# A change to a kernel

A Trainium2 kernel in raw Bass. Each change is traced through the code before it is run; then its result is given, and at the end why.

## The inputs

From the reference program:

~~~python
kernel_name = 'mk_cond_resid_d4_seqx_r4_4c448d'
~~~

The reference program's inputs, by name, type and shape:

~~~text
x: float32 [4, 512, 256]
itok_B_0_8: int32 [4]
itok_B_0_7: int32 [4]
itok_B_0_2: int32 [4]
L0_cond_W1: float32 [10, 256, 64]
L0_cond_b1: float32 [10, 64]
L0_cond_W2: float32 [10, 64, 256]
L0_cond_b2: float32 [10, 256]
L0_cond_gamma: float32 [10, 256]
L0_cond_beta: float32 [10, 256]
L1_cond_weight: float32 [8, 256, 256]
L1_cond_bias: float32 [8, 256]
L2_cond_expert_wi: float32 [4, 256, 1024]
L2_cond_expert_wo: float32 [4, 1024, 256]
L2_cond_share_wi: float32 [3, 256, 1024]
L2_cond_share_wo: float32 [3, 1024, 256]
L2_cond_gate_vecs: float32 [3, 4]
L2_cond_gate_w1: float32 [1024, 256]
L2_cond_gate_w2: float32 [256, 4]
L3_cond_W1: float32 [256, 64]
L3_cond_b1: float32 [64]
L3_cond_v: float32 [64]
~~~

## The kernel

This version passes the check below. Parts that the changes do not touch are left out, as marked.

~~~python
from contextlib import ExitStack
import concourse.bass as bass
from concourse import mybir
ALU = mybir.AluOpType
ACT = mybir.ActivationFunctionType
AX = mybir.AxisListType
F32 = mybir.dt.float32
F32R = mybir.dt.float32r
BF16 = mybir.dt.bfloat16
I32 = mybir.dt.int32
P = 128
NEG = -1e30
LN_EPS = 1e-5
GATE_TEMP = 0.1
class Steps:
    def __init__(self, sem, names, first=0):
        self.sem, self.names, self.first = sem, names.split(), first
    def at(self, i, name):
        return i * len(self.names) + (self.names.index(name) + 1 - self.first * len(self.names))
# ... lines 20 to 25 left out
):
    B, S, D = x.shape
    KD = D // P
    R = S // P
    A = L0_W1.shape[2]
    F = L2_share_wi.shape[2]
    CH = F // P
    NETS = 2 + L2_share_wi.shape[0]
    NG = NETS - 1
# ... lines 35 to 48 left out
    HB = 3
# ... lines 50 to 61 left out
    with ExitStack() as ctx:
        def sb(name, shape, dt=F32):
            return ctx.enter_context(nc.sbuf_tensor(name, shape, dt))
        def psum(name, shape):
            return ctx.enter_context(nc.psum_tensor(name, shape, F32))
        def sem(name):
            return ctx.enter_context(nc.semaphore(name))
        def f32(ap):
            return ap.bitcast(F32)
        ident = sb("ident", [P, P])
        ones = sb("ones", [P, P])
        ones_r = sb("ones_r", [P, P], F32R)
        G = 32
# ... lines 75 to 101 left out
        w1 = sb("w1", [P, KD, A])
# ... lines 103 to 115 left out
        xbT = sb("xbT", [P, KD, S])
# ... lines 117 to 119 left out
        norm = sb("norm", [P, R, D])
# ... lines 121 to 140 left out
        hid_hi = sb("hid_hi", [P, HB, S], F32R)
        hid_lo = sb("hid_lo", [P, HB, S], F32R)
# ... lines 143 to 148 left out
        gate_h = subj_w[:, :, 0:P]
# ... lines 150 to 159 left out
        score_col = sb("score_col", [P, R])
        prefix_max = sb("prefix_max", [P, S + 1])
        suffix_max = sb("suffix_max", [P, S + 1])
        max_row = sb("max_row", [P, S])
        x3_rows = sb("x3_rows", [P, R, D])
        VW = D + 2
        val_hi = sb("val_hi", [P, R, VW], F32R)
        val_lo = sb("val_lo", [P, R, VW], F32R)
        mask = sb("mask", [P, P], BF16)
        shut = sb("shut", [P, R])
# ... lines 170 to 176 stand in the diff
        neg_top = sb("neg_top", [P, R])
        tile_sums_T = sb("tile_sums_T", [P, KD, R])
        tile_exp_sum = sb("tile_exp_sum", [P, R])
        tile_row = sb("tile_row", [P, R])
        tile_pick = sb("tile_pick", [P, R])
        tile_den = sb("tile_den", [P, 2])
        sum_columns = sb("sum_columns", [P, KD, P])
        edge_diag = sb("edge_diag", [P, S // 2])
        q_sign = sb("q_sign", [P, R])
        q_back = sb("q_back", [P, R])
        q_own = sb("q_own", [P, R])
        q_neg = sb("q_neg", [P, R])
        end_top = sb("end_top", [P, 1])
        end_sel = sb("end_sel", [P, R])
        others = sb("others", [P, R])
        other_top = sb("other_top", [P, 1])
        tsum = sb("tsum", [P, VW], F32R)
        values_end = sb("values_end", [P, R, VW])
        zeros = edge_diag[:, 0:S // 2].bitcast(BF16)
# ... lines 196 to 198 left out
        wgt = sb("wgt", [P, 2, S])
        wgt_st = sb("wgt_st", [P, S], F32R)
        prob = sb("prob", [P, 2, S])
# ... lines 202 to 204 left out
        den = sb("den", [P, R])
        rden = sb("rden", [P, R])
        den_late = sb("den_late", [P, R])
        rden_late = sb("rden_late", [P, R])
        out_rows = sb("out_rows", [P, R, D])
# ... lines 210 to 215 left out
        ps_hid = psum("ps_hid", [P, HB, S])
        ps_net = psum("ps_net", [P, 3, S])
        ps_side = psum("ps_side", [P, 2, S])
# ... lines 219 to 234 left out
        evac_act = Steps(sem("evac_act"), "g0 g1 g2 g3")
        evac_dve = Steps(sem("evac_dve"), "g0 g1 g2 g3")
        a_pe = Steps(sem("a_pe"), "hid adapt0 adapt1 y0 y1", 1)
        a_act = Steps(sem("a_act"), "xhi0 xhi1 hid_below hid_up subj_w_hi x1hi0 x1hi1", 1)
        a_dve = Steps(sem("a_dve"), "w1_hi xT0 xT1 xlo0 xlo1 w2_hi w2_up b2_hi b2_lo subj_wT hid_sum hid_hi hid_lo subj_w_lo sum0 sum1 stats sums mean var_eps "
                                    "norm turn0 turn1 xb0 xb1 x1T0 x1T1 x1lo0 x1lo1 x2T0 x2T1", 1)
        a_pool = Steps(sem("a_pool"), "w1_lo w2_lo rstd", 1)
        p_pe = Steps(sem("p_pe"), "xT0 xT1 hid0 adapt0 adapt1 hid1 adapt2 adapt3 subj_wT normT0 normT1 y0 y1")
        p_act = Steps(sem("p_act"), "xT0 xT1 hid0 xb0 hid1 xb1 norm0 subj_wT norm1")
        p_dve = Steps(sem("p_dve"), "stats0 sum1 stats1 aggr0 var_eps0 stats2 norm0 sum3 stats3 aggr1 var_eps1 x1T00 x1T01 norm1 x1T10 x1T11")
        p_pool = Steps(sem("p_pool"), "rstd0 shift0 rstd1 shift1")
        gate_sum = Steps(sem("gate_added"), "g0k0 g0k1 g1k0 g1k1 g2k0 g2k1 g3k0 g3k1")
        c_pe = Steps(sem("c_pe"), "gate_row att score_row tsum out0 out1 out2 out3")
        c_act = Steps(sem("c_act"), "gate_exp x3hi0 x3hi1 att_below att tile_exp wgt exp tsum_hi")
# ... lines 249 to 266 stand in the diff
            return (ps_hid[:, 2], ps_net[:, 1])[h][:, 0:P]
        def tsum_bank(final):
            return ps_net[:, 0, 0:VW] if final else ps_side[:, 0, 0:D]
        def tile_cols(t):
            return slice(t * P, (t + 1) * P)
        def pair_to_split(q, last):
            if last and q >= SLOTS - CH - 1:
                return PAIRS - 2 + q - (SLOTS - CH - 1) if q <= SLOTS - CH else None
            return q // 2 + AHEAD - 1 if q % 2 == 0 else None
        def split_by_vector(b, p):
            return b == B - 1 and p >= PAIRS - 2
# ... lines 278 to 284 left out
        def rows_half(h):
            return slice(h * HS, (h + 1) * HS)
        def chunks(q, last):
            if not (last and q >= SLOTS - CH):
                return [(q // 2, q % 2, slice(0, S), slice(0, S))]
            pair, rows = PAIRS - CH // 2 + q % (CH // 2), rows_half(int(q > HALF0_END))
            return [(pair, 0, rows, rows_half(0)), (pair, 1, rows, rows_half(1))]
        LATE = B - 2
        last_values = values_end[:]
        def par_of(i):
            return par[:, i * NPAR:(i + 1) * NPAR]
        def expert_weight(b, net):
            return par[:, b * NPAR + net:b * NPAR + net + 1]
        def out_bank(t, mode):
# ... lines 299 to 305 stand in the diff
        def side_by_side(weights):
            return weights[:, :, 0:A], weights[:, :, A:2 * A]
        def set_bias_row(v, dve, here, done):
            one = slice(ONE_HI, ONE_HI + 1)
            done(v.tensor_copy(w2_lo[one], b2[one]))
            here("b2_hi")
            done(v.tensor_tensor(w2_lo[ONE_LO:ONE_LO + 1], b2[one], f32(w2_lo[one]), ALU.subtract))
        def store_rows(queue, i, tiles, src):
            queue.dma_start(out[bass.ds(i, 1), tiles.start * P:tiles.stop * P].rearrange("o (r p) d -> p (o r) d", p=P),
                         src[:, tiles]).then_inc(out_stored, 16)
        @block.sync
        def _(sp):
            lang_row, subj_row, type_row = (a.rearrange("(o b) -> o b", o=1) for a in (lang_id, subj_id, type_id))
            def load_blocks(dst, src, sem):
                for k in range(KD):
                    for a in range(P // BK):
                        cols, part = slice(k * P + a * BK, k * P + (a + 1) * BK), slice(a * BK, (a + 1) * BK)
                        sp.dma_start(dst[part, k].rearrange("p (c e) -> p c e", e=BK),
                                     src[:, :, cols].rearrange("o (c j) e -> j (o c) e", j=BK)).then_inc(sem, 16)
            def place_rows(i):
                sp.wait_ge(c_dve.sem, c_dve.at(i, "row_blocks"))
                for a in range(P // BK):
                    for c in range(P // BK):
                        src = row_blocks[a * BK:(a + 1) * BK].rearrange("p (n s) -> p n s", s=P)[:, :, c * BK:(c + 1) * BK]
                        dst = x3_rows[c * BK:(c + 1) * BK].rearrange("p r (k d) -> p (r k) d", d=P)[:, :, a * BK:(a + 1) * BK]
                        sp.dma_start(dst, src).then_inc(rows_in, 16)
            def load_x(i):
                load_blocks(x_blocks, x[bass.ds(i, 1)], blocks_in)
                sp.dma_start(x_rows[:], x[bass.ds(i, 1)].rearrange("o (r p) d -> p (o r) d", p=P)).then_inc(x_in, 16)
            def load_params(i):
                lang = sp.value_load(lang_row[0:1, bass.ds(i, 1)], min_val=0, max_val=L0_W1.shape[0] - 1)
                la = bass.ds(lang, 1)
                with nc.allow_non_contiguous_dma(reason="a few vectors, one element to a partition"):
                    sp.dma_start(w1[:], L0_W1[la].rearrange("o (k p) a -> p (o k) a", p=P)).then_inc(w1_in, 16)
                    sp.dma_start(b1[:], L0_b1[la].rearrange("o a -> a o")).then_inc(b1_in, 16)
                    sp.dma_start(b2[ONE_HI:ONE_HI + 1], L0_b2[la]).then_inc(b2_in, 16)
                    sp.dma_start(w2[:], L0_W2[la].rearrange("o a d -> (o a) d")).then_inc(w2_in, 16)
                    sp.dma_start(beta[:], L0_beta[la].rearrange("o (k p) -> p (o k)", p=P)).then_inc(beta_in, 16)
                    sp.dma_start(gamma[:], L0_gamma[la].rearrange("o (k p) -> p (o k)", p=P)).then_inc(gamma_in, 16)
            def load_subject(i):
# ... lines 346 to 349 left out
                with nc.allow_non_contiguous_dma(reason="one element to a partition"):
                    sp.dma_start(subj_b[:], L1_bias[su].rearrange("o (k p) -> p (o k)", p=P)).then_inc(subj_b_in, 16)
            def load_resident():
                sp.dma_start(type_bc_i[:], type_id.rearrange("(o b) -> o b", o=1).to_broadcast([P, B])).then_inc(types_in, 16)
                sp.dma_start(gate_vecs[:], L2_gate_vecs.rearrange("(o t) e -> o (t e)", o=1).to_broadcast([P, NT * NE])).then_inc(small_in, 16)
                with nc.allow_non_contiguous_dma(reason="two vectors, one element to a partition"):
                    sp.dma_start(att_b[0:A], L3_b1.rearrange("(a o) -> a o", o=1)).then_inc(small_in, 16)
# ... lines 357 to 360 left out
            def load_gate():
# ... lines 362 to 364 left out
                sp.dma_start(gate_w1[:], L2_gate_w1.rearrange("(c p) d -> p c d", p=P)).then_inc(gate_in, 16)
            def load_half(b, h, kind):
                slot, net, part = h % 2, NET_AT[h // 2], h % 2
                if not (isinstance(b, int) and b == 0 and h < 2):
                    sp.wait_ge(w_lo_ready, b * PAIRS + HP * (h - 1))
# ... lines 370 to 375 left out
                sp.dma_start(raw_wi[:, slot], wi.rearrange("o (k p) f -> p (o k) f", p=P)).then_inc(raw_in[slot], 16)
                sp.dma_start(raw_wo[:, slot], wo.rearrange("o (c p) d -> p (o c) d", p=P)).then_inc(raw_in[slot], 16)
            def store(i, half):
                sp.wait_ge(c_dve.sem, c_dve.at(i, f"out{2 * half + 1}"))
                store_rows(sp, i, slice(2 * half, 2 * half + 2), out_rows)
            def batch(b, first, last):
                kind = None
                for h in range(HALVES):
                    if h == 2:
                        kind = sp.value_load(type_row[0:1, bass.ds(b, 1)], min_val=0, max_val=NT - 1)
                    if first and h == 1:
                        load_resident()
                        sp.wait_ge(raw_in[0], 32)
# ... lines 389 to 392 left out
                    if h == 3 and not last:
                        sp.wait_ge(x2_lo_ready, KD * (b + 1))
                        load_x(b + 1)
                    if first and 2 <= h < 2 + GATE_COPIES:
                        done = h - 2
                        if done:
                            sp.wait_ge(gate_rows_in, 16 * done)
                        else:
                            sp.wait_ge(gate_row_in, 16 * NG)
                        sp.dma_start(gate_w2_rows[1 << done:2 << done], gate_w2_rows[0:1 << done]).then_inc(gate_rows_in, 16)
# ... lines 403 to 406 left out
                    if h == 6 and not last:
                        load_subject(b + 1)
                    if h == 8 and not first and not last:
                        for half in range(2):
                            store(b - 1, half)
            load_params(0)
            load_subject(0)
            batch(0, True, False)
# ... lines 415 to 425 stand in the diff
        @block.tensor
        def _(pe):
            mm = nc.tensor.matmul
            def product(dst, pairs, before_lo=None, before_last_hi=None):
                for t, (lh, ll, rh, _) in enumerate(pairs):
                    if before_last_hi and t == len(pairs) - 1:
                        pe.wait_ge(*before_last_hi)
                    mm(dst, ll, rh, start=(t == 0), stop=False)
# ... lines 434 to 439 left out
            def product_both(dst, weights, before_lo):
                for k in range(KD):
                    mm(dst, weights[:, k], opT_hi[:, k], start=(k == 0), stop=False)
# ... lines 443 to 467 left out
            def stage_a(slot, i, after_c):
                if slot == A_SLOT["hid"]:
                    if after_c:
                        pe.wait_ge(c_dve.sem, c_dve.at(i - 2, "out3"))
# ... lines 472 to 474 left out
                    product_both(ps_side[:, 0], w1_st, (a_dve.sem, a_dve.at(i, "xlo1"))).then_inc(a_pe.sem, 1)
# ... lines 476 to 480 left out
                            pe.wait_ge(a_dve.sem, a_dve.at(i, "hid_lo"))
# ... lines 482 to 567 left out
            def transpose_rows(t, bank):
                for r in (2 * t, 2 * t + 1):
                    for k in range(KD):
                        c = (r % 2) * D + k * P
                        last = nc.tensor.transpose(bank[:, c:c + P], x3T[:, k, r * P:(r + 1) * P], ident[:])
                return last
# ... lines 574 to 600 left out
            def pooled(tiles, i, mode):
                pe.wait_ge(c_dve.sem, c_dve.at(i, "tsum_lo"))
                for t in tiles:
                    if tiles[0] == 2 and mode == "loop":
# ... lines 605 to 610 left out
                for t in tiles:
                    mm(out_bank(t, mode), wgt_st[:, tile_cols(t)], tsum[:], start=False, stop=True).then_inc(c_pe.sem, 1)
            def last_gates(slot):
                if slot == END_GATE:
                    pe.wait_ge(c_dve.sem, c_dve.at(LATE, "tsum_lo"))
                    pe.wait_ge(gate_sum.sem, gate_sum.at(B - 1, "g3k1"))
                    gate_columns().then_inc(e_pe.sem, 1)
                if slot == END_GATE + 1:
                    pe.wait_ge(e_act.sem, e_act.at(0, "gate_h"))
                    gate_scores().then_inc(e_pe.sem, 1)
            def last_att(h):
                for k in range(KD):
                    pe.wait_ge(e_dve.sem, e_dve.at(0, f"last1{k}" if h else "comb3"))
                    for n in range(2):
                        last = mm(att_bank(h)[n * A:(n + 1) * A], att_w[:, k], x3T[:, k, tile_cols(2 * h + n)],
                                  start=(k == 0), stop=(k == KD - 1), skip_group_check=True)
                last.then_inc(e_pe.sem, 1)
            def last_scores(h):
                pe.wait_ge(e_dve.sem, e_dve.at(0, "v_wide"))
                pe.wait_ge(e_act.sem, e_act.at(0, f"att{h}"))
                for n in range(2):
                    t = 2 * h + n
                    last = mm(end_scores[t * G:(t + 1) * G], att_v_bc[:, n], att_end[:, tile_cols(h)], start=True, stop=True, skip_group_check=True)
                last.then_inc(e_pe.sem, 1)
            def last_attention():
# ... lines 636 to 647 stand in the diff
                last_tile_sums()
# ... lines 649 to 658 stand in the diff
                for t in range(R):
                    last = mm(tsum_bank(True)[t * G:(t + 1) * G], edge_diag[:, t * G:(t + 1) * G], last_values[:, t], start=True, stop=True, skip_group_check=True)
                last.then_inc(e_pe.sem, 1)
            def last_maxima():
                pe.wait_ge(e_dve.sem, e_dve.at(0, "max"))
                for h in range(2):
# ... lines 665 to 682 stand in the diff
                    return
                tiles = chunks(q, halved)
                if len(tiles) == 2 or q % 2 == 0:
                    pe.wait_ge(w_lo_ready, b * PAIRS + tiles[0][0] + 1)
                if not (first and q < HB):
                    pe.wait_ge(hid_lo_ready, b * SLOTS + q - HB + 1)
                for t, (pair, n, rows, cols) in enumerate(tiles):
                    w, c = pair % RING, slice(n * P, (n + 1) * P)
                    dst = ps_hid[:, ring(b, q), cols]
# ... lines 692 to 709 left out
            def second_product_halved(b, q):
                net, tiles, c = NG - 1, chunks(q, True), q % (CH // 2)
# ... lines 712 to 718 left out
                if split_by_vector(b, tiles[0][0]):
                    pe.wait_ge(end_wo_lo_ready, tiles[0][0] - PAIRS + 3)
# ... lines 721 to 771 left out
        def _(act):
            fn = nc.scalar.activation
# ... lines 774 to 784 left out
                    act.wait_ge(a_dve.sem, a_dve.at(i, "hid_hi"))
# ... lines 786 to 793 left out
            def stage_c(slot, i):
# ... lines 795 to 801 left out
                if slot == C_SLOT["att"]:
                    act.wait_ge(c_pe.sem, c_pe.at(i, "att"))
                    fn(attT[:], ps_side[A:P, 0], ACT.Copy).then_inc(c_act.sem, 1)
                if slot == C_SLOT["att"] + 1:
                    act.wait_ge(c_dve.sem, c_dve.at(i, "att_sum"))
                    fn(attT[:], attT[:], ACT.Tanh).then_inc(c_act.sem, 1)
                attention(slot, i, False)
            def attention(slot, i, final):
                if slot == C_SLOT["exp"]:
                    act.wait_ge(c_dve.sem, c_dve.at(i, "max2"))
# ... lines 812 to 830 left out
            def tile_sums_copy(pe_s, act_s, n, dst, final):
                act.wait_ge(pe_s.sem, pe_s.at(n, "tsum"))
                fn(dst, tsum_bank(final), ACT.Copy).then_inc(act_s.sem, 1)
            def gate_hidden():
                act.wait_ge(e_pe.sem, e_pe.at(0, "gate_h"))
                for o in range(KD):
                    last = fn(gate_h[:, o], ps_side[:, 0, o:o + 1].to_broadcast([P, P]), ACT.Relu)
                last.then_inc(e_act.sem, 1)
            def gated(n):
                half = netT[:, n, :, rows_half(1)]
                act.wait_ge(e_dve.sem, e_dve.at(0, "gates"))
                fn(half, half, ACT.Copy, scale=gates[:, GATE_OF[n]:GATE_OF[n] + 1]).then_inc(e_act.sem, 1)
            def last_gates(slot):
                if slot == END_GATE - 1:
                    act.wait_ge(end_row_ready, 1)
                    fn(netT[:, NG - 1, :, 0:HS], ps_net[:, GROUP_BANKS[NG - 1][0]].rearrange("p (k s) -> p k s", k=KD), ACT.Copy).then_inc(e_act.sem, 1)
                    gate_hidden()
                if slot == END_GATE:
                    act.wait_ge(e_dve.sem, e_dve.at(0, "gate_max"))
                    fn(gate_e[:], ps_side[:, 1, 0:NG], ACT.Exp, bias=neg_gmax[:], accum_out=gate_den[:]).then_inc(e_act.sem, 1)
                if slot == END_GATE + 1:
                    gated(1)
            def last_rows():
# ... lines 854 to 872 stand in the diff
                    last.then_inc(e_act.sem, 1)
                def probabilities(h):
                    act.wait_ge(e_dve.sem, e_dve.at(0, f"arg{h}"))
                    for t in (2 * h, 2 * h + 1):
# ... lines 877 to 888 stand in the diff
                if free:
                    act.wait_ge(net_chunk_done, b * SLOTS + 2 * (p - RING) + 2)
                c = slice((p % HP) * 2 * P, (p % HP + 1) * 2 * P)
                fn(wi_hi[:, w], raw_wi[:, half % 2, :, c], ACT.Copy)
                raw, net = raw_wo[:, half % 2, 2 * (p % HP):2 * (p % HP) + 2], NET_AT[half // 2]
                if net < 2:
                    act.wait_ge(mix_ready, 1)
                    fn(wo_hi[:, w], raw, ACT.Copy, scale=expert_weight(b, net))
                    fn(raw, raw, ACT.Copy, scale=expert_weight(b, net)).then_inc(w_hi_ready, 1)
                else:
                    fn(wo_hi[:, w], raw, ACT.Copy).then_inc(w_hi_ready, 1)
            def split_x2(b):
                for k in range(KD):
                    act.wait_ge(a_dve.sem, a_dve.at(b, f"x2T{k}"))
                    fn(x2T_hi[:, k], next_x2T[:, k], ACT.Copy).then_inc(x2_hi_ready, 1)
            def evacuate(b, net):
# ... lines 905 to 907 left out
                fn(netT[:, net, 1], ps_net[:, GROUP_BANKS[net][1]], ACT.Copy).then_inc(evac_act.sem, 1)
            def batch(b, first, last):
                for q in range(SLOTS):
# ... lines 911 to 915 left out
                    fn(hid_hi[:, ring(b, q)], ps_hid[:, ring(b, q)], ACT.Relu).then_inc(hid_hi_ready, 1)
                    if first and q == 1:
                        split_weights(0, AHEAD - 1, False)
                        act.wait_ge(par_step, 2)
                        fn(gate_prob[:], gate_prob[:], ACT.Exp, scale=1.0 / GATE_TEMP).then_inc(par_exp_done, 1)
# ... lines 921 to 999 left out
            act.wait_ge(e_pool.sem, e_pool.at(0, "late3"))
            store_rows(act, LATE, slice(2, 4), norm)
        @block.vector
        def _(dve):
# ... lines 1004 to 1097 left out
            def gate_chain(part, i, final):
                pe_s, act_s, dve_s, n = c_steps(i, final)
                if part == 1:
                    if final:
                        dve.wait_ge(e_pe.sem, e_pe.at(0, "logits"))
                    else:
                        dve.wait_ge(c_dve.sem, c_dve.at(i, "gate_scores"))
                    v.tensor_reduce(neg_gmax[:], ps_side[:, 1, 0:NG] if final else gate_logits[:], AX.X, ALU.max, negate=True).then_inc(dve_s.sem, 1)
                if part == 2:
                    dve.wait_ge(act_s.sem, act_s.at(n, "gate_exp"))
# ... lines 1108 to 1112 left out
            def last_gates(slot):
                if slot == SLOTS - 2 * CH:
                    for q in range(R):
                        part = slice(q * G, (q + 1) * G)
# ... lines 1117 to 1121 left out
                    last.then_inc(e_dve.sem, 1)
                if slot == SLOTS - 2 * CH + 1:
                    dve.wait_ge(e_dve.sem, e_dve.at(0, "q_sign"))
                    v.tensor_scalar(q_back[:], q_sign[:], -1.0, None, ALU.mult)
                    v.tensor_scalar(q_own[:], q_sign[:], 0.0, None, ALU.is_equal).then_inc(e_dve.sem, 1)
                    dve.wait_ge(e_dve.sem, e_dve.at(0, "q_own"))
                    v.scalar_tensor_tensor(out=shut[:], in0=q_sign[:], scalar=par_of(B - 1)[:, 2:3], in1=q_own[:], op0=ALU.is_equal, op1=ALU.max)
                    v.scalar_tensor_tensor(out=q_neg[:], in0=q_back[:], scalar=par_of(B - 1)[:, 2:3], in1=q_own[:],
                                           op0=ALU.is_equal, op1=ALU.max).then_inc(e_dve.sem, 1)
# ... lines 1131 to 1136 stand in the diff
                    v.tensor_copy(v_columns[0:A, 0:1], att_v[0:A])
                    v.tensor_copy(att_b[A:P], att_b[0:A])
                    v.tensor_copy(v_columns[A:P, 1:2], att_v[A:P]).then_inc(e_dve.sem, 1)
                if slot == SLOTS - CH + 2:
                    dve.wait_ge(e_dve.sem, e_dve.at(0, "v_columns"))
                    for n in range(2):
                        last = v.tensor_copy(att_v_bc[:, n], v_columns[:, n:n + 1].to_broadcast([P, G]))
                    last.then_inc(e_dve.sem, 1)
                if slot == END_GATE - 1:
                    last_gate_terms()
                if slot == END_GATE:
                    for part in (1, 2):
                        gate_chain(part, B - 1, True)
                for n in {END_GATE: (0,), END_GATE + 1: (1, 2), END_GATE + 2: (3,)}.get(slot, ()):
                    if n > 0:
                        dve.wait_ge(e_dve.sem, e_dve.at(0, f"comb{n - 1}"))
                    half = x3T[:, :, rows_half(0)]
                    v.scalar_tensor_tensor(out=half, in0=netT[:, n, :, rows_half(0)], scalar=gates[:, GATE_OF[n]:GATE_OF[n] + 1], in1=half,
                                           op0=ALU.mult, op1=ALU.add).then_inc(e_dve.sem, 1)
            def last_gate_terms():
                dve.wait_ge(net_chunk_done, (B - 1) * SLOTS + HALF0_END + 1)
                v.tensor_copy(end_row[:], ps_net[:, GROUP_BANKS[NG - 1][0]].rearrange("p (k s) -> p k s", k=KD)[:, :, 0]).then_inc(end_row_ready, 1)
                dve.wait_ge(end_row_ready, 1)
                for k in range(KD):
                    dve.wait_ge(gate_sum.sem, gate_sum.at(B - 1, f"g{NG - 1}k{k}") - 1)
                    v.scalar_tensor_tensor(out=gate_acc[:], in0=gate_w1[:, GATE_OF[NG - 1] * KD + k], scalar=end_row[:, k:k + 1], in1=gate_acc[:],
                                           op0=ALU.mult, op1=ALU.add).then_inc(gate_sum.sem, 1)
            def last_rows():
                half = x3T[:, :, rows_half(1)]
                dve.wait_ge(e_pool.sem, e_pool.at(0, "comb1"))
                v.scalar_tensor_tensor(out=half, in0=netT[:, NG - 2, :, rows_half(1)],
                                       scalar=gates[:, GATE_OF[NG - 2]:GATE_OF[NG - 2] + 1], in1=half, op0=ALU.mult, op1=ALU.add).then_inc(e_dve.sem, 1)
                dve.wait_ge(e_dve.sem, e_dve.at(0, "mid"))
                dve.wait_ge(net_chunk_done, B * SLOTS)
                for k in range(KD):
                    v.scalar_tensor_tensor(out=half[:, k], in0=ps_net[:, GROUP_BANKS[NG - 1][1], k * HS:(k + 1) * HS],
                                           scalar=gates[:, GATE_OF[NG - 1]:GATE_OF[NG - 1] + 1], in1=half[:, k],
                                           op0=ALU.mult, op1=ALU.add).then_inc(e_dve.sem, 1)
                v.memset(last_values[:, :, D:VW], 1.0).then_inc(e_dve.sem, 1)
            def stage_c(slot, i):
# ... lines 1177 to 1180 left out
                if slot == C_SLOT["gate_split"]:
# ... lines 1182 to 1184 left out
                    v.tensor_tensor(gate_acc_lo[:], gate_acc[:], f32(gate_acc_hi[:]), ALU.subtract).then_inc(c_dve.sem, 1)
# ... lines 1186 to 1235 left out
            def exponents(part, f, row):
                n = (part.stop - part.start) // P
                return v.tensor_tensor(prob[:, f, part].rearrange("p (t j) -> p t j", j=P),
                                       mask[:].rearrange("p (o j) -> p o j", o=1).to_broadcast([P, n, P]),
                                       row.rearrange("p (t j) -> p t j", j=P), ALU.subtract)
# ... lines 1241 to 1243 left out
                def done(ins):
                    ins.then_inc(c_dve.sem, 1)
# ... lines 1246 to 1255 left out
            def tops():
# ... lines 1257 to 1259 left out
            def top(par_c):
# ... lines 1261 to 1265 left out
            def weight_bias(top):
                return v.tensor_scalar(w_bias[:], shut[:], NEG, top[:, 0:1], ALU.mult, ALU.add)
# ... lines 1268 to 1289 left out
            def attention(slot, i, final):
                row, par_c, whole = score_bank, par_of(i), slice(0, S)
# ... lines 1292 to 1299 left out
                if slot == C_SLOT["scores"]:
                    dve.wait_ge(c_pe.sem, c_pe.at(i, "score_row"))
                    diag = prob[:, 0].rearrange("p (t j) -> p t j", j=P)
                    v.tensor_tensor(diag, row.rearrange("p (t j) -> p t j", j=P),
                                    ident[:].rearrange("p (o j) -> p o j", o=1).to_broadcast([P, R, P]), ALU.mult).then_inc(c_dve.sem, 1)
                    here("diag")
                    v.tensor_reduce(score_col[:], diag, AX.X, ALU.add).then_inc(c_dve.sem, 1)
                if slot == C_SLOT["prefix"]:
                    prefix_scan(row, whole, par_c[:, 4:5], NEG).then_inc(c_dve.sem, 1)
                    here("prefix")
                    max_with_prefix(row, whole, par_c).then_inc(c_dve.sem, 1)
                if slot == C_SLOT["suffix"]:
                    suffix_scan(row, whole, par_c[:, 3:4], NEG).then_inc(c_dve.sem, 1)
# ... lines 1313 to 1316 left out
                if slot == C_SLOT["edge"]:
                    here("max2")
                    exponents(whole, 0, max_row[:]).then_inc(c_dve.sem, 1)
                if slot == C_SLOT["exp"]:
                    vector_tile_sums(i)
                if slot == C_SLOT["split"]:
                    dve.wait_ge(c_act.sem, c_act.at(i, "wgt"))
                    v.tensor_copy(wgt_st[:], wgt[:, 0]).then_inc(c_dve.sem, 1)
                    dve.wait_ge(c_act.sem, c_act.at(i, "exp"))
                    v.tensor_copy(prob_hi[:], prob[:, 0]).then_inc(c_dve.sem, 1)
                    here("phi")
                    v.tensor_tensor(prob_lo[:], prob[:, 0], f32(prob_hi[:]), ALU.subtract).then_inc(c_dve.sem, 1)
                if slot == C_SLOT["tsum"]:
                    part = slice(2 * G, 3 * G)
                    v.tensor_tensor(wgt_st[part], wgt[part, 0], f32(wgt_st[part]), ALU.subtract).then_inc(c_dve.sem, 1)
# ... lines 1332 to 1335 left out
            def last_attention():
                par_c = par_of(B - 1)
                def here(name):
                    dve.wait_ge(e_dve.sem, e_dve.at(0, name))
                def done(ins):
                    ins.then_inc(e_dve.sem, 1)
                def late_divisors(half):
                    tiles = (2 * half, 2 * half + 1)
                    dve.wait_ge(c_pe.sem, c_pe.at(LATE, f"out{tiles[1]}"))
                    done(divisors(tiles, "late", par_of(LATE), den_late))
                    here(f"late_den{half}")
                    done(v.reciprocal(rden_late[:, 2 * half:2 * half + 2], den_late[:, 2 * half:2 * half + 2]))
                dve.wait_ge(e_pe.sem, e_pe.at(0, "score1"))
                done(v.tensor_reduce(end_top[:], end_scores, AX.X, ALU.max))
                here("top")
# ... lines 1351 to 1397 stand in the diff
                    last = v.tensor_tensor(den[:, t:t + 1], out_bank(t, mode)[:, D:D + 1], par_c[:, 6 + t:7 + t], ALU.mult)
                return last
            def output(n, i):
                tiles = (2 * n, 2 * n + 1)
                dve.wait_ge(c_pe.sem, c_pe.at(i, f"out{tiles[1]}"))
                divisors(tiles, "loop", par_of(i), den).then_inc(c_dve.sem, 1)
                dve.wait_ge(c_dve.sem, c_dve.at(i, f"den{n}"))
                v.reciprocal(rden[:, 2 * n:2 * n + 2], den[:, 2 * n:2 * n + 2]).then_inc(c_dve.sem, 1)
# ... lines 1406 to 1408 left out
                for t in tiles:
                    v.scalar_tensor_tensor(out=out_rows[:, t], in0=out_bank(t, "loop")[:, 0:D], scalar=rden[:, t:t + 1], in1=x3_rows[:, t],
# ... lines 1411 to 1484 left out
                def done(ins):
                    ins.then_inc(p_dve.sem, 1)
# ... lines 1487 to 1585 left out
            v.memset(edge_diag[:], 0.0).then_inc(zeros_ready, 1)
# ... lines 1587 to 1599 left out
            v.memset(f32(val_lo[:, :, D:VW]), 0.0).then_inc(const_step, 1)
# ... lines 1601 to 1609 left out
        def _(pool):
            g = nc.gpsimd
            def stage_a(slot, i):
                if slot == A_SLOT["w1"] + 1:
                    pool.wait_ge(a_dve.sem, a_dve.at(i, "w1_hi"))
                    g.tensor_tensor(side_by_side(w1_st)[1], w1[:], f32(side_by_side(w1_st)[0]), ALU.subtract).then_inc(a_pool.sem, 1)
                if slot == A_SLOT["w2"]:
                    pool.wait_ge(a_dve.sem, a_dve.at(i, "w2_hi"))
                    g.tensor_tensor(w2_lo[0:A], w2[:], f32(w2_hi[0:A]), ALU.subtract).then_inc(a_pool.sem, 1)
                if slot == A_SLOT["stats"]:
                    pool.wait_ge(a_dve.sem, a_dve.at(i, "var_eps"))
                    g.tensor_tensor(rstd[:], var_eps[:], half_pow[:], ALU.pow).then_inc(a_pool.sem, 1)
            def last_rows():
                pool.wait_ge(base_ready, B)
                half = x3T[:, :, rows_half(1)]
                for n in range(NG - 2):
                    if n > 0:
# ... lines 1627 to 1633 stand in the diff
                w, half = p % RING, p // HP
                pool.wait_ge(w_hi_ready, b * PAIRS + p + 1)
                c = slice((p % HP) * 2 * P, (p % HP + 1) * 2 * P)
                t = slice(2 * (p % HP), 2 * (p % HP) + 2)
                if split_by_vector(b, p):
                    g.tensor_tensor(wi_lo[:, w], raw_wi[:, half % 2, :, c], f32(wi_hi[:, w]), ALU.subtract).then_inc(w_lo_ready, 1)
                    return
                g.tensor_tensor(wi_lo[:, w], raw_wi[:, half % 2, :, c], f32(wi_hi[:, w]), ALU.subtract)
                g.tensor_tensor(wo_lo[:, w], raw_wo[:, half % 2, t], f32(wo_hi[:, w]), ALU.subtract).then_inc(w_lo_ready, 1)
# ... lines 1643 to 1656 left out
            g.memset(ident[:], 0.0).then_inc(const_ready, 1)
# ... lines 1658 to 1670 left out
            g.tensor_tensor(wi_lo[:, 0], raw_wi[:, 0, :, 0:2 * P], f32(wi_hi[:, 0]), ALU.subtract).then_inc(first_wi_lo, 1)
            pool.wait_ge(w_hi_ready, 1)
            g.tensor_tensor(wo_lo[:, 0], raw_wo[:, 0, 0:2], f32(wo_hi[:, 0]), ALU.subtract).then_inc(w_lo_ready, 1)
# ... lines 1674 to 1680 left out
            g.tensor_tensor(side_by_side(att_w_st)[1], att_w[:], f32(side_by_side(att_w_st)[0]), ALU.subtract).then_inc(att_w_ready, 1)
            g.iota(tile_i[:], pattern=[[1, R]], base=0, channel_multiplier=-1)
            g.iota(prob[:, 0, 0:P].bitcast(I32), pattern=[[1, P]], base=0, channel_multiplier=-1).then_inc(const_ready, 1)
# ... lines 1684 to 1715 left out
~~~

## The check

Each version is built for the chip and then run in the instruction-level simulator with its race detector on. The run must end, and the outputs must be finite and agree with the reference within bounds. A version can fail by a data race, a semaphore race, a deadlock, NaN or inf, wrong values, a read of memory that it has not written, or a refusal by the build. The simulator fills memory that was never written with NaN and refuses most reads of bytes that still belong to an earlier tile.

## Change 1, to the kernel above

~~~diff
--- before.py
+++ after.py
@@ -170,7 +170,8 @@
         top_min = sb("top_min", [P, R])
         top_max = sb("top_max", [P, R])
         tile_top = sb("tile_top", [P, R])
-        below_top = sb("below_top", [P, R])
+        below_top = sb("below_top", [P, R, 3])
+        lo_rows = sb("lo_rows", [P, 2])
         own_sel = sb("own_sel", [P, R])
         own_top = sb("own_top", [P, 1])
         w_bias = sb("w_bias", [P, R])
@@ -249,18 +250,21 @@
         c_dve = Steps(sem("c_dve"), "gate_hi gate_lo gate_scores gate_max gate_rec gates comb00 comb10 comb01 comb11 comb02 comb12 comb03 comb13 x3lo0 x3lo1 row_blocks mask "
                                     "att_sum att_hi att_lo diag score_col prefix max1 suffix tops top neg_top sel own bias max2 val_hi val_lo arg sums sum_columns den_hi den_lo "
                                     "wgt_hi phi plo wgt_lo tsum_lo den0 rden0 out0 out1 den1 rden1 out2 out3")
-        e_pe = Steps(sem("e_pe"), "gate_h logits att0 rows0 att1 score0 score1 score_col rows1 tops tsum max0 max1 out2 out3 out0 out1")
-        e_act = Steps(sem("e_act"), "last0 gate_h gate_exp gated0 gated1 att0 rows0 att1 score_col rows1 edge tsum wgt0 wgt1 exp1 exp0 late2 late3")
+        e_pe = Steps(sem("e_pe"), "gate_h logits att0 rows0 att1 rows1 score0 score1 score_col tops tsum max0 max1 out0 out1 out2 out3")
+        e_act = Steps(sem("e_act"), "last0 gate_h gate_exp gated0 gated1 att0 rows0 att1 rows1 score_col edge tsum wgt0 exp0 wgt1 exp1 late1 late2 late3")
         e_dve = Steps(sem("e_dve"), "q_sign q_own q_shut q_neg top_sel mask v_columns v_wide gate_max gate_rec gates comb0 comb1 comb2 comb3 mid last10 last11 ones "
-                                    "top sel prefix suffix max1 max2 bias others below other max late_den0 late_rden0 arg1 arg0 late0 late1 late_den1 late_rden1 "
-                                    "den2 den3 rden1 out2 out3 den0 den1 rden0 out0 out1")
-        e_pool = Steps(sem("e_pool"), "comb0 comb1 late2 late3")
+                                    "top sel prefix suffix others below max1 max2 other max bias late_den0 late_rden0 late0 arg0 arg1 tsum_st w0 late_den1 late_rden1 w1 "
+                                    "den0 den1 rden0 out0 out1 den3 rden1 out2 out3")
+        e_pool = Steps(sem("e_pool"), "comb0 comb1 w_hi0 w_hi1 late1 late2 late3")
         block = ctx.enter_context(nc.Block())
         def c_steps(i, final):
             return (e_pe, e_act, e_dve, 0) if final else (c_pe, c_act, c_dve, i)
         score_bank = ps_side[:, 1]
         end_scores, end_tops = ps_side[:, 1, 0:P], ps_side[:, 0, 0:R]
-        top_sel, tsum_end = xbT[:, 0].rearrange("p (t j) -> p t j", j=P), xbT[:, 1, 0:VW]
+        top_sel = xbT[:, 0].rearrange("p (t j) -> p t j", j=P)
+        w_hi_end, w_end = hid_hi[:, 0], hid_lo[:, 0]
+        tsum_hi_end, tsum_end = hid_hi[:, 1, 0:VW], hid_lo[:, 1, 0:VW]
+        edge_cols = edge_diag[:, 0:P].rearrange("p (t g) -> p t g", g=G)[:, :, 0:3]
         def max_bank(h):
             return ps_side[:, h, 0:HS]
         def att_bank(h):
@@ -299,7 +303,7 @@
             if mode == "late":
                 return (ps_net[:, 1], ps_net[:, 2], ps_hid[:, 0], ps_hid[:, 1])[t][:, 0:VW]
             if mode == "final":
-                return (ps_hid[:, 2], ps_side[:, 0], ps_side[:, 1], ps_net[:, 0])[t][:, 0:VW]
+                return (ps_hid[:, 2], ps_net[:, 0], ps_side[:, 0], ps_side[:, 1])[t][:, 0:VW]
             return ps_side[:, t % 2, 0:VW]
         def adapted_bank(r):
             return (ps_net[:, 0], ps_net[:, 1], ps_hid[:, 0], ps_hid[:, 1])[r][:, 0:D]
@@ -415,11 +419,12 @@
             for b in range(1, B - 1):
                 batch(b, False, False)
             batch(B - 1, False, True)
-            sp.wait_ge(e_dve.sem, e_dve.at(0, "late1"))
+            sp.wait_ge(e_dve.sem, e_dve.at(0, "late0"))
+            sp.wait_ge(e_pool.sem, e_pool.at(0, "late1"))
             store_rows(sp, LATE, slice(0, 2), norm)
-            sp.wait_ge(e_dve.sem, e_dve.at(0, "out3"))
-            store_rows(sp, B - 1, slice(2, 4), out_rows)
-            for t in (0, 1):
+            sp.wait_ge(e_dve.sem, e_dve.at(0, "out1"))
+            store_rows(sp, B - 1, slice(0, 2), out_rows)
+            for t in (2, 3):
                 sp.wait_ge(e_dve.sem, e_dve.at(0, f"out{t}"))
                 store_rows(sp, B - 1, slice(t, t + 1), out_rows)
             sp.wait_ge(out_stored, 32 * B + 16)
@@ -636,12 +641,12 @@
                 last_att(0)
                 transpose_rows(0, ps_hid[:, 0]).then_inc(e_pe.sem, 1)
                 last_att(1)
+                transpose_rows(1, ps_hid[:, 1]).then_inc(e_pe.sem, 1)
                 last_scores(0)
                 last_scores(1)
                 for h in range(2):
                     last = mm(ps_hid[:, 2, 2 * h:2 * h + 2], att_end[:, tile_cols(h)], v_columns[:], start=True, stop=True)
                 last.then_inc(e_pe.sem, 1)
-                transpose_rows(1, ps_hid[:, 1]).then_inc(e_pe.sem, 1)
                 pe.wait_ge(e_dve.sem, e_dve.at(0, "sel"))
                 mm(end_tops, ones[:], end_sel[:], start=True, stop=True).then_inc(e_pe.sem, 1)
                 pooled((0, 1), LATE, "late")
@@ -649,10 +654,8 @@
                 last_maxima()
                 pe.wait_ge(e_act.sem, e_act.at(0, "rows1"))
                 pooled((2, 3), LATE, "late")
-                last_weighted(0)
-                last_weighted(1)
+                last_pooled(0)
                 last_pooled(1)
-                last_pooled(0)
             def last_tile_sums():
                 pe.wait_ge(e_dve.sem, e_dve.at(0, "ones"))
                 pe.wait_ge(e_act.sem, e_act.at(0, "edge"))
@@ -665,18 +668,15 @@
                     for n in range(2):
                         last = mm(max_bank(h)[:, tile_cols(n)], top_sel[:, 2 * h + n], max_row[:, 0:P], start=True, stop=True)
                     last.then_inc(e_pe.sem, 1)
-            def last_weighted(half):
-                if half:
-                    pe.wait_ge(e_act.sem, e_act.at(0, "wgt1"))
-                else:
-                    pe.wait_ge(e_act.sem, e_act.at(0, "wgt0"))
-                    pe.wait_ge(e_dve.sem, e_dve.at(0, "arg0"))
-                for t in (2 * half, 2 * half + 1):
-                    mm(out_bank(t, "final"), wgt[:, 1, tile_cols(t)], tsum_end, start=True, stop=False)
             def last_pooled(half):
+                tiles = (2 * half, 2 * half + 1)
                 pe.wait_ge(e_act.sem, e_act.at(0, f"exp{half}"))
-                for t in (2 * half, 2 * half + 1):
-                    mm(out_bank(t, "final"), prob[:, 1, tile_cols(t)], last_values[:, t], start=False, stop=True).then_inc(e_pe.sem, 1)
+                pe.wait_ge(e_dve.sem, e_dve.at(0, "tsum_st"))
+                for t in tiles:
+                    mm(out_bank(t, "final"), prob[:, 1, tile_cols(t)], last_values[:, t], start=True, stop=False)
+                pe.wait_ge(e_dve.sem, e_dve.at(0, f"w{half}"))
+                for t in tiles:
+                    mm(out_bank(t, "final"), w_end[:, tile_cols(t)], tsum_end, start=False, stop=True).then_inc(e_pe.sem, 1)
             def first_product(b, q, first, halved):
                 if first and q < 2:
                     row_product(q, 1).then_inc(hid_done, 1)
@@ -854,19 +854,16 @@
                 for h in range(2):
                     act.wait_ge(e_pe.sem, e_pe.at(0, f"att{h}"))
                     fn(att_end[:, tile_cols(h)], att_bank(h), ACT.Tanh, bias=att_b[:]).then_inc(e_act.sem, 1)
-                    if h:
-                        act.wait_ge(e_pe.sem, e_pe.at(0, "score_col"))
-                        fn(score_col[:], ps_hid[:, 2, 0:R], ACT.Copy).then_inc(e_act.sem, 1)
                     act.wait_ge(e_pe.sem, e_pe.at(0, f"rows{h}"))
                     fn(last_values[:, 2 * h:2 * h + 2, 0:D], ps_hid[:, h].rearrange("p (r d) -> p r d", d=D), ACT.Copy).then_inc(e_act.sem, 1)
+                act.wait_ge(e_pe.sem, e_pe.at(0, "score_col"))
+                fn(score_col[:], ps_hid[:, 2, 0:R], ACT.Copy).then_inc(e_act.sem, 1)
             def late_out():
                 act.wait_ge(e_dve.sem, e_dve.at(0, "late_rden1"))
-                for t in (2, 3):
+                for t in (1, 2, 3):
                     fn(norm[:, t], out_bank(t, "late")[:, 0:D], ACT.Copy, scale=rden_late[:, t:t + 1]).then_inc(e_act.sem, 1)
             def last_probabilities():
                 def weights(h):
-                    if h:
-                        act.wait_ge(e_dve.sem, e_dve.at(0, "arg1"))
                     act.wait_ge(e_pe.sem, e_pe.at(0, f"max{h}"))
                     for n in range(2):
                         last = weight_exp(2 * h + n, 1, max_bank(h)[:, tile_cols(n)])
@@ -877,12 +874,12 @@
                         last = prob_exp(t, 1)
                     last.then_inc(e_act.sem, 1)
                 act.wait_ge(e_dve.sem, e_dve.at(0, "below"))
-                fn(edge_diag[:, 0:P:G], below_top[:], ACT.Exp).then_inc(e_act.sem, 1)
-                tile_sums_copy(e_pe, e_act, 0, tsum_end, True)
-                weights(0)
-                weights(1)
-                probabilities(1)
-                probabilities(0)
+                fn(edge_cols, below_top[:], ACT.Exp).then_inc(e_act.sem, 1)
+                tile_sums_copy(e_pe, e_act, 0, tsum_hi_end, True)
+                for h in range(2):
+                    act.wait_ge(e_dve.sem, e_dve.at(0, "bias"))
+                    weights(h)
+                    probabilities(h)
             def split_weights(b, p, free):
                 w, half = p % RING, p // HP
                 act.wait_ge(raw_in[half % 2], 32 * ((HALVES // 2) * b + half // 2 + 1))
@@ -1131,6 +1128,8 @@
                     dve.wait_ge(e_dve.sem, e_dve.at(0, "q_shut"))
                     v.tensor_scalar(q_neg[:], q_neg[:], NEG, None, ALU.mult).then_inc(e_dve.sem, 1)
                 if slot == SLOTS - 2 * CH + 2:
+                    v.tensor_reduce(lo_rows[:, 0:1], ident[:, 1:P:G], AX.X, ALU.add)
+                    v.tensor_reduce(lo_rows[:, 1:2], ident[:, 2:P:G], AX.X, ALU.add)
                     v.tensor_copy(top_sel, ident[:, 0:P:G].rearrange("p (t o) -> p t o", o=1).to_broadcast([P, R, P])).then_inc(e_dve.sem, 1)
                 if slot == SLOTS - CH + 1:
                     make_mask(B - 1, True)
@@ -1351,47 +1350,56 @@
                 done(v.tensor_scalar(end_sel[:], ident[:, 0:P:G], end_top[:, 0:1], None, ALU.mult))
                 done(prefix_scan(end_scores, slice(0, P), par_c[:, 4:5], NEG))
                 done(suffix_scan(end_scores, slice(S - P, S), par_c[:, 3:4], NEG))
+                dve.wait_ge(e_pe.sem, e_pe.at(0, "tops"))
+                done(v.tensor_tensor(others[:], end_tops, q_neg[:], ALU.add))
+                dve.wait_ge(e_act.sem, e_act.at(0, "score_col"))
+                wide = [c.rearrange("p (t o) -> p t o", o=1).to_broadcast([P, R, 3]) for c in (score_col[:], end_tops)]
+                done(v.tensor_tensor(below_top[:], wide[0], wide[1], ALU.subtract))
                 here("prefix")
                 done(max_with_prefix(end_scores, slice(0, P), par_c))
                 here("max1")
                 done(v.tensor_tensor(max_row[:, 0:P], max_row[:, 0:P], suffix_max[:, S - P + 1:S + 1], ALU.max))
-                done(weight_bias(end_top))
-                dve.wait_ge(e_pe.sem, e_pe.at(0, "tops"))
-                done(v.tensor_tensor(others[:], end_tops, q_neg[:], ALU.add))
-                dve.wait_ge(e_act.sem, e_act.at(0, "score_col"))
-                done(v.tensor_tensor(below_top[:], score_col[:], end_tops, ALU.subtract))
                 here("others")
                 done(v.tensor_reduce(other_top[:], others[:], AX.X, ALU.max))
                 here("other")
                 done(v.tensor_scalar(max_row[:, 0:P], max_row[:, 0:P], other_top[:, 0:1], None, ALU.max))
+                done(weight_bias(end_top))
                 late_divisors(0)
-                dve.wait_ge(e_pe.sem, e_pe.at(0, "max1"))
-                done(exponents(rows_half(1), 1, max_bank(1)))
-                dve.wait_ge(e_act.sem, e_act.at(0, "wgt0"))
-                done(exponents(rows_half(0), 1, max_bank(0)))
                 here("late_rden0")
-                for t in (0, 1):
-                    done(v.scalar_tensor_tensor(out=norm[:, t], in0=out_bank(t, "late")[:, 0:D], scalar=rden_late[:, t:t + 1], in1=x3_rows[:, t],
-                                                op0=ALU.mult, op1=ALU.add))
+                done(v.scalar_tensor_tensor(out=norm[:, 0], in0=out_bank(0, "late")[:, 0:D], scalar=rden_late[:, 0:1], in1=x3_rows[:, 0],
+                                            op0=ALU.mult, op1=ALU.add))
+                for h in range(2):
+                    dve.wait_ge(e_pe.sem, e_pe.at(0, f"max{h}"))
+                    done(exponents(rows_half(h), 1, max_bank(h)))
+                dve.wait_ge(e_act.sem, e_act.at(0, "tsum"))
+                done(v.scalar_tensor_tensor(out=tsum_end, in0=f32(tsum_hi_end), scalar=lo_rows[:, 1:2], in1=tsum_bank(True),
+                                            op0=ALU.mult, op1=ALU.subtract))
+                def weights_split(half):
+                    rows = rows_half(half)
+                    dve.wait_ge(e_pool.sem, e_pool.at(0, f"w_hi{half}"))
+                    done(v.scalar_tensor_tensor(out=w_end[:, rows], in0=f32(w_hi_end[:, rows]), scalar=lo_rows[:, 0:1], in1=wgt[:, 1, rows],
+                                                op0=ALU.mult, op1=ALU.subtract))
                 def out_tile(t):
                     done(v.scalar_tensor_tensor(out=out_rows[:, t], in0=out_bank(t, "final")[:, 0:D], scalar=rden[:, t:t + 1],
                                                 in1=last_values[:, t, 0:D], op0=ALU.mult, op1=ALU.add))
+                weights_split(0)
                 late_divisors(1)
+                weights_split(1)
                 dve.wait_ge(out_stored, 32 * LATE)
-                for half in (1, 0):
+                for half in range(2):
                     tiles = (2 * half, 2 * half + 1)
-                    for t in tiles:
+                    for t in ((3,) if half else tiles):
                         dve.wait_ge(e_pe.sem, e_pe.at(0, f"out{t}"))
-                        done(divisors((t,), "final", par_c, den))
+                        done(divisors(tiles if half else (t,), "final", par_c, den))
                     here(f"den{tiles[1]}")
                     done(v.reciprocal(rden[:, 2 * half:2 * half + 2], den[:, 2 * half:2 * half + 2]))
                     here(f"rden{half}")
                     for t in tiles:
                         out_tile(t)
             def divisors(tiles, mode, par_c, den):
-                if mode != "final":
+                if mode != "final" or len(tiles) > 1:
                     t = slice(tiles[0], tiles[1] + 1)
-                    banks = ps_side[:] if mode == "loop" else (ps_net[:, 1:3], ps_hid[:, 0:2])[tiles[0] // 2]
+                    banks = ps_side[:] if mode != "late" else (ps_net[:, 1:3], ps_hid[:, 0:2])[tiles[0] // 2]
                     return v.tensor_tensor(den[:, t], banks[:, :, D:D + 1].rearrange("p t o -> p (t o)"),
                                            par_c[:, 6 + tiles[0]:7 + tiles[1]], ALU.mult)
                 for t in tiles:
@@ -1627,7 +1635,10 @@
                         pool.wait_ge(e_pool.sem, e_pool.at(0, f"comb{n - 1}"))
                     pool.wait_ge(e_act.sem, e_act.at(0, f"gated{n}"))
                     g.tensor_tensor(half, netT[:, n, :, rows_half(1)], half, ALU.add).then_inc(e_pool.sem, 1)
-                for t in (2, 3):
+                for h in range(2):
+                    pool.wait_ge(e_act.sem, e_act.at(0, f"wgt{h}"))
+                    g.tensor_copy(w_hi_end[:, rows_half(h)], wgt[:, 1, rows_half(h)]).then_inc(e_pool.sem, 1)
+                for t in (1, 2, 3):
                     pool.wait_ge(e_act.sem, e_act.at(0, f"late{t}"))
                     g.tensor_tensor(norm[:, t], norm[:, t], x3_rows[:, t], ALU.add).then_inc(e_pool.sem, 1)
             def split_weights(b, p):
~~~

### Trace

1. Hunks in order, as facts.
   - `below_top` becomes [P, R, 3] and `lo_rows` [P, 2] is added, 40 bytes per partition in all.
   - The step lists `e_pe`, `e_act`, `e_dve`, `e_pool` are reordered. `tsum_end` moves to `hid_lo[:, 1]`, with new names on `hid_hi[:, 0:2]` and `hid_lo[:, 0]`, and `edge_cols` is new.
   - The final banks become `ps_hid` 2, `ps_net` 0, `ps_side` 0, `ps_side` 1.
   - The sync queue stores tiles 0-1 together, then 2 and 3.
   - TensorE moves `rows1` earlier and merges `last_weighted` into `last_pooled`.
   - ScalarE moves `score_col`, adds late tile 1, drops the `arg1` wait, and adds a `bias` wait.
   - VectorE adds `lo_rows`, reorders the attention tail, drops the `wgt0` wait, and adds `tsum_st`, `w0`, `w1`.
   - GpSimd adds two copies and late tile 1.

2. Do the increments follow the new lists?
   - VectorE issues top, sel, prefix, suffix, others, below, max1, max2, other, max, bias, late_den0, late_rden0, late0, arg0, arg1, tsum_st, w0, late_den1, late_rden1, w1. Then come den0, den1, rden0, out0, out1, and with `(3,)` den3, rden1, out2, out3. The list agrees.
   - ScalarE gives att0 rows0 att1 rows1 score_col edge tsum wgt0 exp0 wgt1 exp1 late1 late2 late3, which agrees.
   - TensorE gives rows1 before score0, and out0 to out3 ascending, which agrees.
   - GpSimd gives comb0 comb1 w_hi0 w_hi1 late1 late2 late3, which agrees.

3. Can the waits cycle? TensorE sends tops after sel; others and below need tops and `score_col`, which precede them. `max` frees `last_maxima`. ScalarE `wgt0` needs bias and max0; `exp0` needs arg0; `w0` needs w_hi0, which needs wgt0. `late_den1` needs the late out3, issued after max1 and rows1. `last_pooled(0)` needs exp0, tsum_st and w0, none of which needs a final output. No cycle appears.

4. Is the new arithmetic right?
   - `lo_rows[:, 0]` sums identity columns 1, 33, 65, 97, so it is 1 at partitions with p % 32 = 1. Column 1 marks p % 32 = 2.
   - `edge_cols` puts the exponent in columns 0-2 of each 32-column group, so `tsum_bank(True)` holds each tile sum on three partitions.
   - `tsum_end` is hi − sum at remainder 2 and −sum elsewhere; `w_end` is hi − w at remainder 1 and −w elsewhere.
   - The three products are w_hi·hi, w_lo·hi and w_hi·lo, signs cancelling, and the other partitions carry zero sums.
   - `att_v_bc` spans G columns, so the scores agree inside a group. Values hold.

5. Are the reused bytes free? `hid_hi[:, 1]` is written by ScalarE after PE `tsum`. TensorE completes matmuls in program order, so the last second products that read the ring have ended. `hid_lo[:, 0]` and `hid_hi[:, 0]` are written later still, behind wgt0 and w_hi0. `edge_diag` backs `zeros`; ScalarE's write waits for below, a count that also covers prefix and suffix. Who else reads `zeros` is in lines left out.

6. Are the new final banks free?
   - Tile 0 takes `ps_hid` 2, whose `score_col` read precedes exp0 on ScalarE.
   - Tile 1 takes `ps_net` 0, read by ScalarE tsum and then by VectorE tsum_st; `pe.wait_ge(e_dve.sem, e_dve.at(0, "tsum_st"))` closes both.
   - Tiles 2 and 3 take `ps_side` 0 and 1. Here exp1 covers wgt0 and wgt1, and tsum_st covers arg0 and arg1.
   - `divisors((2, 3), ...)` waits on out3, the later matmul, before it reads both banks.

7. Who reads the maxima in between? `max_bank(h)` is `ps_side[:, h, 0:HS]`, one bank per h.
   - ScalarE: `act.wait_ge(e_dve.sem, e_dve.at(0, "bias"))`, then `act.wait_ge(e_pe.sem, e_pe.at(0, f"max{h}"))`, then `weight_exp(2 * h + n, 1, max_bank(h)[:, tile_cols(n)])`.
   - VectorE: `dve.wait_ge(e_pe.sem, e_pe.at(0, f"max{h}"))`, then `done(exponents(rows_half(h), 1, max_bank(h)))`.
   - For h = 0 both are released by max0 and read `ps_side` bank 0 on all four quadrants.

8. Does any other wait order that pair? ScalarE waits for arg0 only in `probabilities(0)`, after `weights(0)`. Bias precedes arg0 by five steps, so it says nothing about arg0. VectorE first waits on a ScalarE step after the maxima at `e_act.at(0, "tsum")`, issued after arg0 and arg1 and itself before wgt0. GpSimd's w_hi0 reaches VectorE only at `weights_split(0)`, again after both reads. No path runs from wgt0 to arg0 or from arg0 to wgt0.

9. The old lines ran VectorE on bank 1 while ScalarE had bank 0, then swapped behind `e_dve.at(0, "arg1")` and `e_act.at(0, "wgt0")`. Both waits are deleted, and their only visible use was to keep two readers off one bank. The Trainium skill's PSUM page says that ScalarE and VectorE accessing the same bank and quadrant together raise a collision, read against read included, with wrong data returned. `last_gates` likewise makes ScalarE wait `end_row_ready` after VectorE reads the same bank.

10. For h = 1: `weights(1)` follows exp0, hence arg0, but arg1 is not covered, and VectorE's arg1 waits only for max1. The second pair is also unordered, on bank 1.

11. Remaining places.
    - Late tile 1 is `ps_net` 2 on ScalarE, while VectorE's late0 reads `ps_net` 1: different banks.
    - GpSimd touches only `wgt`, `w_hi_end`, `norm` and `x3_rows`, all SBUF.
    - Each new VectorE instruction has at most one PSUM tensor.
    - The stores add 32(B−1) + 48 = 32B + 16, which matches the final wait.

12. Weighing: counts, values, buffers and stores hold. The one fault is the pair of unordered ScalarE and VectorE reads of `ps_side` banks 0 and 1, first met at wgt0 against arg0. No semaphore separates them on any schedule, so a detector that follows ordering should report a PSUM bank conflict. The remaining doubt is whether it counts two reads as a conflict. The forecast is a data race.

Verdict before the run: it fails with a data race (chance of passing: 17 in 100).

### Result

The version failed with a data race.

~~~text
PsumBankConflict: PSUM bank conflict (core 0): Activation READ(ps_side) and the earlier DVE READ(ps_side) both use PSUM bank 6, partitions 0-31, and nothing orders them: the earlier instruction is DVE instruction #714 and engine Activation is only synchronized with DVE instructions through #710.
Prior Instruction I-6179 : DVE TensorTensor wait:S[e_pe]>=12 out=[dt.float32@prob_set+512:[[1024, 128], [1, 256]]] in=[dt.bfloat16@mask_set:[[128, 128], [0, 2], [1, 128]], dt.float32@ps_side_set:[[1024, 128], [1, 256]]] op=AluOpType.subtract  update:S[e_dve]++1
Current Instruction I-4884 : ACT Activation wait:S[e_pe]>=12 out=[dt.float32@wgt_set+512:[[1024, 128], [1, 128]]] in=[dt.float32@ps_side_set:[[1024, 128], [1, 128]], dt.float32@w_bias_set:[[4, 128], [1, 1]], -1, 0] func=ActivationFunctionType.Exp 
~~~

## Trying a fix

Steps 7 to 10 found it: wait value 12 is `max0`, DVE #714 is `arg0`, and #710, Activation's last synchronized DVE instruction, is `bias`; bank 6 is `ps_side` 0. Waiting for `arg{h}` before `weights(h)` orders both banks and still covers `bias`.

~~~diff
--- before.py
+++ after.py
@@ -878,5 +878,5 @@
                 tile_sums_copy(e_pe, e_act, 0, tsum_hi_end, True)
                 for h in range(2):
-                    act.wait_ge(e_dve.sem, e_dve.at(0, "bias"))
+                    act.wait_ge(e_dve.sem, e_dve.at(0, f"arg{h}"))
                     weights(h)
                     probabilities(h)
~~~

Each ScalarE read of `max_bank(h)` now follows the VectorE read of that bank, for both h. VectorE reaches `arg0` and `arg1` without needing `wgt0` or `wgt1`, so the wait closes no cycle, and no count changes. While `wgt0` reads bank 0, `arg1` may read bank 1, which is allowed. The remaining risk is a second fault that the early stop hid, in the reused `hid_hi` and `hid_lo` bytes or in the values; the printed lines show none. Chance of passing: 84 in 100.

The patched version passed the check.

The run confirms that both pairs of maxima reads are now ordered and that no further fault shows in the simulator; the patched version was not run on a chip. The patch cures the fault. It gives up an overlap: `wgt0` now follows `late_den0`, `late_rden0`, `late0` and `arg0`, where `bias` and `max0` released it before. The `arg{h}` wait in `probabilities` is now redundant.

## Why change 1 failed

The deciding rule is on the Trainium skill's PSUM page: two engines may not access one bank and quadrant at once, read against read included. In the first kernel the engines took opposite banks, and the waits on `arg1` and `wgt0` guarded the swap. The page reports error 1004 and wrong data for overlapping reads, so a run on a chip could end with both if the two overlap.

The trace in hindsight. The forecast was right, by the right cause. Steps 7 and 8 decided it: one `max0` releases both reads and no path joins `wgt0` to `arg0`.

Step 8 is wrong in one count: "Bias precedes arg0 by five steps". The steps after `bias` are `late_den0`, `late_rden0`, `late0` and `arg0`, so it is four, as #710 and #714 show.

The result settles the doubt in step 12: the detector does count two reads as a conflict. The second pair, in step 10, is not named by the failing run; the patched version orders it with the `arg1` wait.

Step 2's place for `late1` to `late3` after `exp1` rests on a call order in left-out lines, and step 5 left the other readers of `zeros` open. The check of the patched version passed with both as they stand.

To carry over. Accesses by two different engines to one PSUM bank and quadrant need a semaphore path between them, even when both only read. Two waits on one shared producer do not give that path. So when a change drops a wait between two such accesses, look for another path that orders them.
